# A change to a kernel

A Trainium2 kernel in raw Bass. Each change is traced through the code before it is run; then its result is given, and at the end why.

## The inputs

The reference program's inputs, by name, type and shape:

~~~text
x: float32 [12500, 64]
src: int32 [212500]
dst: int32 [212500]
edge_type_4: int32 [212500]
edge_weight: float32 [212500]
L0_gnn_W: float32 [4, 64, 64]
L0_gnn_b: float32 [4, 64]
L0_gnn_w_ih: float32 [192, 64]
L0_gnn_w_hh: float32 [192, 64]
L0_gnn_b_ih: float32 [192]
L0_gnn_b_hh: float32 [192]
L1_gnn_W1a: float32 [64, 128]
L1_gnn_b1a: float32 [128]
L1_gnn_W1b: float32 [128, 128]
L1_gnn_b1b: float32 [128]
L1_gnn_W2a: float32 [128, 128]
L1_gnn_b2a: float32 [128]
L1_gnn_W2b: float32 [128, 64]
L1_gnn_b2b: float32 [64]
L2_gnn_W: float32 [64, 64]
L2_gnn_b: float32 [64]
L2_gnn_gamma: float32 [64]
L2_gnn_beta: float32 [64]
L3_gnn_W_self: float32 [64, 64]
L3_gnn_b_self: float32 [64]
L3_gnn_W_neigh: float32 [64, 64]
L3_gnn_b_neigh: float32 [64]
~~~

## The kernel

This version passes the check below. Parts that the changes do not touch are left out, as marked.

~~~python
import concourse.bass as bass
from concourse import mybir
from contextlib import ExitStack
N = 12500
H = 64
E = 212500
K = 4
HID = 128
P = 128
NT = -(-N // P)
NP = NT * P
LAST = N - (NT - 1) * P
RING = 64
GROUP = 8
BLOCK = 32
TP = -(-E // (P * RING)) * RING
FULL = E // P
TR = TP // P
ROUNDS = TP // RING
OHS = 16
STEPS = 4
GIN1, GIN2, GCN, SAGE = 4, 5, 6, 7
PASSES = 8
EPS = 1e-5
CH = 14
NCH = NT // CH
NO_NODE = 20000
def build(nc, x, src, dst, edge_type, edge_weight, g_W, g_b, g_w_ih, g_w_hh, g_b_ih, g_b_hh,
          W1a, b1a, W1b, b1b, W2a, b2a, W2b, b2b, gcn_W, gcn_b, gamma, beta,
          W_self, b_self, W_neigh, b_neigh, out):
    fp32, bf16, i32 = mybir.dt.float32, mybir.dt.bfloat16, mybir.dt.int32
    ALU, ACT, AX = mybir.AluOpType, mybir.ActivationFunctionType, mybir.AxisListType
    ds = bass.ds
    typed = [nc.dram_tensor(f"typed_table{i}", [NP * K, 3 * H], bf16) for i in range(2)]
    gin1_table = nc.dram_tensor("gin1_table", [NP, 3 * H], bf16)
    gin2_table = nc.dram_tensor("gin2_table", [NP, 3 * HID], bf16)
    gcn_table = nc.dram_tensor("gcn_table", [NP, 3 * H], bf16)
    sage_table = nc.dram_tensor("sage_table", [NP, 3 * H], bf16)
    tables = [typed[0], typed[1], typed[0], typed[1], gin1_table, gin2_table, gcn_table, sage_table]
    def width(p):
        return HID if p == GIN2 else H
    ctx = ExitStack()
    with ctx:
        def sb(name, shape, dt):
            return ctx.enter_context(nc.sbuf_tensor(name, shape, dt))
        def bank(name):
            return ctx.enter_context(nc.psum_tensor(name, [P, 512], fp32))
        def sem(name):
            return ctx.enter_context(nc.semaphore(name))
        x_all = sb("x_all", [P, NT, H], fp32)
        h_all = sb("h_all", [P, NT, H], fp32)
        big = sb("big", [P, NT * P], fp32)
        ring = sb("ring", [P, RING * 3 * H], bf16)
        onehot = sb("onehot", [P, OHS, 3 * P], bf16)
        onehot_edge = sb("onehot_edge", [P, 3 * P], bf16)
        typed_idx = sb("typed_idx", [P, TP], i32)
        src_idx = sb("src_idx", [P, TP], i32)
        dst_f = sb("dst_f", [P, TP], fp32)
        w_f = sb("w_f", [P, TP], fp32)
        idx_stage = sb("idx_stage", [P, 2, BLOCK], i32)
        zeros = sb("zeros", [P, 3 * HID], bf16)
        ones_bf = sb("ones_bf", [P, 1], bf16)
        ones_row = sb("ones_row", [1, P], fp32)
        ones_mean = sb("ones_mean", [P, P], fp32)
        eps_col = sb("eps_col", [P, 1], fp32)
        iota_row = sb("iota_row", [P, P], fp32)
        iota_col = sb("iota_col", [P, 1], fp32)
        bound_col = sb("bound_col", [P, 1], fp32)
        ident = sb("ident", [P, P], fp32)
        pick_last = sb("pick_last", [P, NT], fp32)
        mask_last = sb("mask_last", [P, 1], fp32)
        node_ids = sb("node_ids", [P, P], fp32)
        open_col = sb("open_col", [P, 1], fp32)
        first_open = sb("first_open", [1, NT + 1], i32)
        count = sb("count", [P, NT], fp32)
        inv_count = sb("inv_count", [P, NT], fp32)
        deg_rsqrt = sb("deg_rsqrt", [P, NT], fp32)
        agg_sum = sb("agg_sum", [P, HID], fp32)
        aggT = sb("aggT", [H + 1, P], fp32)
        aggT_wide = sb("aggT_wide", [P, P], fp32)
        hT_cur = sb("hT_cur", [H + 1, P], fp32)
        hT_new = sb("hT_new", [H + 1, P], fp32)
# ... lines 83 to 119 left out
        ln_sum = sb("ln_sum", [P, CH], fp32)
        w_half = sb("w_half", [P, TP], bf16)
        raw = big[:, 0:7 * TP].rearrange("p (a n) -> p a n", a=7)
        raw_i = raw.bitcast(i32)
        raw_src, raw_dst, raw_type, raw_w_e = raw_i[:, 0, :], raw_i[:, 1, :], raw_i[:, 2, :], raw[:, 3, :]
        src_lin, typed_lin, dst_lin = raw[:, 4, :], raw[:, 5, :], raw[:, 6, :]
        featT = big[0:H, :]
        gin_h = big[:, :].rearrange("p (d f) -> p d f", f=HID)
        squares = big[:, 0:NT * H]
        w_parts = big[:, NT * H:NT * H + 3 * TP].rearrange("p (a n) -> p a n", a=3)
        below = h_all[0:NT, :, :].rearrange("p d f -> p (d f)")[:, 0:TP]
        ring_stage = ring[:, 0:2 * CH * 3 * H].rearrange("p (b d f) -> p b d f", b=2, d=CH)
        ps_agg, ps_count, ps_T, ps_gates = bank("ps_agg"), bank("ps_count"), bank("ps_T"), bank("ps_gates")
        ps_typed, ps_u, ps_v, ps_T2 = bank("ps_typed"), bank("ps_u"), bank("ps_v"), bank("ps_T2")
        loaded = sem("loaded")
        pads_set = sem("pads_set")
        consts_made = sem("consts_made")
        dve_consts = sem("dve_consts")
        w_turned = sem("w_turned")
        w_copied = sem("w_copied")
        edges_linear = sem("edges_linear")
        edges_turned = sem("edges_turned")
        edges_copied = sem("edges_copied")
        last_dst = sem("last_dst")
        open_counted = sem("open_counted")
        open_turned = sem("open_turned")
        open_ready = sem("open_ready")
        idx_staged = [sem(f"idx_staged{i}") for i in range(2)]
        pool_go = sem("pool_go")
        group_landed = [sem(f"group_landed{i}") for i in range(RING // GROUP)]
        gathered = sem("gathered")
        tile_used = sem("tile_used")
        onehot_ready = sem("onehot_ready")
        agg_ready = sem("agg_ready")
        sum_ready = sem("sum_ready")
        aggT_ready = sem("aggT_ready")
        aggT_copied = sem("aggT_copied")
        hT_cur_ready = sem("hT_cur_ready")
        gates_ready = sem("gates_ready")
        sig_ready = sem("sig_ready")
        cand_ready = sem("cand_ready")
# ... lines 161 to 205 left out
        EDGE_ROWS = E // TP
        EDGE_REST = E - EDGE_ROWS * TP
        LOADS = 4 * 3 + 2 + 25
        ALL_LOADED = 16 * LOADS
        @block.sync
        def _(sp):
            sp.wait_ge(pads_set, 2)
            for a, t in ((0, src), (1, dst), (2, edge_type), (3, edge_weight)):
                to = raw[:, 3, :] if a == 3 else raw_i[:, a, :]
                for r0, r1 in ((0, 112), (112, EDGE_ROWS)):
                    sp.dma_start(to[r0:r1, :], t[r0 * TP:r1 * TP].rearrange("(p n) -> p n", n=TP)
                                 ).then_inc(loaded, 16)
                sp.dma_start(to[EDGE_ROWS:EDGE_ROWS + 1, 0:EDGE_REST],
                             t[EDGE_ROWS * TP:E].rearrange("(p n) -> p n", p=1)).then_inc(loaded, 16)
            sp.dma_start(x_all[:, 0:NT - 1, :],
                         x[0:(NT - 1) * P, :].rearrange("(d p) f -> p d f", p=P)).then_inc(loaded, 16)
            sp.dma_start(x_all[0:LAST, NT - 1, :], x[(NT - 1) * P:N, :]).then_inc(loaded, 16)
            sp.wait_ge(edges_copied, TR)
            for p in range(PASSES):
                idx = typed_idx if p < STEPS else src_idx
                def stage_block(b, half):
                    sp.dma_start(idx_stage[:, half, :], idx[:, ds(b * BLOCK, BLOCK)]
                                 ).then_inc(idx_staged[half], 16)
                def relay(i, g):
                    sp.wait_ge(group_landed[g], (i + 1 + ROUNDS * p) * 16 * GROUP)
                    sp.sem_inc(gathered, GROUP)
                stage_block(0, 0)
                stage_block(1, 1)
                half = RING // GROUP // 2
                with sp.Fori(0, ROUNDS - 1) as i:
                    for g in range(half):
                        relay(i, g)
                    stage_block(i * 2 + 2, 0)
                    for g in range(half, 2 * half):
                        relay(i, g)
                    stage_block(i * 2 + 3, 1)
                for g in range(2 * half):
                    relay(ROUNDS - 1, g)
        @block.gpsimd
        def _(pool):
            nc.gpsimd.memset(raw_i[:, 0, :], 0)
            nc.gpsimd.memset(raw_i[:, 1, :], NO_NODE)
            nc.gpsimd.memset(raw_i[:, 2, :], 0)
            nc.gpsimd.memset(raw[:, 3, :], 0.0).then_inc(pads_set, 1)
            nc.gpsimd.memset(x_all[:, NT - 1, :], 0.0).then_inc(pads_set, 1)
            nc.gpsimd.iota(iota_row[:, :], pattern=[[1, P]], base=0, channel_multiplier=0,
                           allow_small_or_imprecise_dtypes=True)
            nc.gpsimd.iota(iota_col[:, :], pattern=[[0, 1]], base=0, channel_multiplier=1,
                           allow_small_or_imprecise_dtypes=True)
            nc.gpsimd.iota(bound_col[:, :], pattern=[[0, 1]], base=P, channel_multiplier=P,
                           allow_small_or_imprecise_dtypes=True)
            nc.gpsimd.memset(zeros[:, :], 0.0)
            nc.gpsimd.memset(ones_bf[:, :], 1.0)
            nc.gpsimd.memset(ones_row[:, :], 1.0)
            nc.gpsimd.memset(ones_mean[:, :], 1.0 / N)
            nc.gpsimd.memset(eps_col[:, :], EPS)
            nc.gpsimd.memset(first_open[:, 0:1], 0)
            nc.gpsimd.memset(gate_in_w[:, 3 * H:4 * H], 0.0)
            nc.gpsimd.memset(gate_h_w[:, 2 * H:3 * H], 0.0)
            nc.gpsimd.memset(agg_sum[:, :], 0.0)
            nc.gpsimd.memset(row_new[:, :], 0.0)
            pool.drain()
            for t in (aggT, hT_cur, hT_new):
                nc.gpsimd.memset(t[H:H + 1, :], 1.0)
            pool.drain().then_inc(consts_made, 1)
            for p in range(PASSES):
                F3 = 3 * width(p)
                slots = RING * H // width(p)
                if p < SAGE:
                    pool.wait_ge(table_written, 16 * NT * (p + 1))
                else:
                    for i in range(2):
                        pool.wait_ge(sage_written[i], 16 * len(range(i, NCH, 2)))
                pool.sem_inc(pool_go, 1)
                with pool.Fori(0, ROUNDS) as i:
                    for t in range(RING):
                        if t % BLOCK == 0:
                            pool.wait_ge(idx_staged[t // BLOCK], (i + 1 + ROUNDS * p) * 16)
                            pool.sem_inc(pool_go, 1)
                        if t % GROUP == 0:
                            pool.wait_ge(tile_used, i * RING + (FULL * p + t + GROUP + RING - slots))
                            pool.sem_inc(pool_go, 1)
                        s = t % slots
                        pool.indirect_dma_start(
                            out=ring[:, s * F3:(s + 1) * F3], out_offset=None, in_=tables[p].ap(),
                            in_offset=bass.IndirectOffsetOnAxis(
                                ap=idx_stage[:, t // BLOCK, t % BLOCK:t % BLOCK + 1], axis=0)
                        ).then_inc(group_landed[t // GROUP], 16)
        @block.tensor
        def _(pe):
# ... lines 296 to 306 left out
            pe.wait_ge(edges_linear, 1)
            turn = [ps_u, ps_v]
            for j in range(TR):
                if j >= 2:
                    pe.wait_ge(edges_copied, j - 1)
                for a, t in enumerate((src_lin, typed_lin, dst_lin, raw_w_e)):
                    last = nc.tensor.transpose(turn[j % 2][:, a * P:(a + 1) * P], t[:, j * P:(j + 1) * P],
                                               ident[:, :])
                last.then_inc(edges_turned, 1)
            pe.wait_ge(edges_copied, TR)
            q = TP // 4
            for c, b in enumerate((ps_u, ps_v, ps_typed, ps_T2)):
                last = nc.tensor.matmul(b[0:NT, 0:q], pick_last[:, :], dst_f[:, c * q:(c + 1) * q],
                                        start=True, stop=True)
            last.then_inc(last_dst, 1)
            pe.wait_ge(open_counted, 1)
            nc.tensor.matmul(ps_count[0:1, 0:NT], open_col[0:NT, :], ident[0:NT, 0:NT],
                             start=True, stop=True).then_inc(open_turned, 1)
            pe.wait_ge(w_copied, 1)
            def typed_rows(p, d):
                pe.wait_ge(row_ready, NT * (p + 1) + 1 + d)
                nc.tensor.transpose(ps_T2[:, 0:P], row_new[:, :], ident[:, :]).then_inc(rowT_ready, 1)
                pe.wait_ge(rowT_copied, NT * (p + 1) + 1 + d)
                nc.tensor.matmul(ps_typed[:, 0:K * H], hT_new[:, :], typed_w[:, :],
                                 start=True, stop=True).then_inc(typed_ready, 1)
            with pe.Fori(0, NT) as d:
                typed_rows(-1, d)
            pe.wait_ge(open_ready, 1)
            for p in range(PASSES):
                F3 = 3 * width(p)
                slots = RING * H // width(p)
                parts = 3 if p == SAGE else 1
                def tile_product(onehots, t, last):
                    rows_t = ring[:, ds((t % slots) * F3, F3)]
                    for a in range(parts):
                        oh = onehots[:, a * P:(a + 1) * P] if isinstance(onehots, bass.AP) else onehots(a)
                        if p == 0:
                            nc.tensor.matmul(ps_count[:, 0:1], oh, ones_bf[:, :], start=False, stop=last)
                        ins = nc.tensor.matmul(ps_agg[:, 0:F3], oh, rows_t, start=False,
                                               stop=last and a == parts - 1)
                    return ins
                def node_tile(d):
                    lo = pe.value_load(first_open[0:1, ds(d, 1)], min_val=0, max_val=FULL)
                    hi = pe.value_load(first_open[0:1, ds(d + 1, 1)], min_val=0, max_val=FULL)
                    nc.tensor.matmul(ps_agg[:, 0:F3], zeros[:, 0:P], zeros[:, 0:F3], start=True, stop=False)
                    if p == 0:
                        nc.tensor.matmul(ps_count[:, 0:1], zeros[:, 0:P], zeros[:, 0:1], start=True, stop=False)
                    with pe.If(lo < hi):
                        with pe.Fori(lo, hi) as t:
                            pe.wait_ge(onehot_ready, t + d + (1 + (FULL + NT) * p))
                            pe.wait_ge(gathered, t + (1 + TP * p))
                            slot = (t % OHS) * 3 * P
                            flat = onehot[:, :, :].rearrange("p s n -> p (s n)")
                            tile_product(lambda a: flat[:, ds(slot + a * P, P)], t, False
                                         ).then_inc(tile_used, 1)
                    pe.wait_ge(onehot_ready, hi + d + (1 + (FULL + NT) * p))
                    pe.wait_ge(gathered, hi + (1 + TP * p))
                    tile_product(lambda a: onehot_edge[:, a * P:(a + 1) * P], hi, True).then_inc(agg_ready, 1)
                    here = NT * p + 1
                    if p == SAGE:
                        pe.wait_ge(x_cur_ready, d + 1)
                        nc.tensor.transpose(ps_T2[:, 0:P], row_new[:, :], ident[:, :]).then_inc(xT_ready, 1)
                    pe.wait_ge(sum_ready, here + d)
                    nc.tensor.transpose(ps_T[:, 0:P], agg_sum[:, :], ident[:, :]).then_inc(aggT_ready, 1)
                    if p < STEPS:
                        pe.wait_ge(hT_cur_ready, here + d)
                        nc.tensor.matmul(ps_gates[:, 0:4 * H], hT_cur[:, :], gate_h_w[:, :],
                                         start=True, stop=False)
                        pe.wait_ge(aggT_copied, here + d)
                        nc.tensor.matmul(ps_gates[:, 0:4 * H], aggT[:, :], gate_in_w[:, :],
                                         start=False, stop=True).then_inc(gates_ready, 1)
                        if p < STEPS - 1:
                            typed_rows(p, d)
                    elif p in (GIN1, GIN2):
                        base = NT * (p - GIN1) + 1
                        pe.wait_ge(aggT_copied, here + d)
                        if p == GIN1:
                            nc.tensor.matmul(ps_u[:, 0:P], w1a[:, :], aggT[0:H, :],
                                             start=True, stop=True).then_inc(u_ready, 1)
                        else:
                            nc.tensor.matmul(ps_u[:, 0:P], w2a[:, :], aggT_wide[:, :],
                                             start=True, stop=True).then_inc(u_ready, 1)
                        pe.wait_ge(u_copied, base + d)
                        O = HID if p == GIN1 else H
                        nc.tensor.matmul(ps_v[:, 0:O], uT[:, :], (w1b if p == GIN1 else w2b)[:, :],
                                         start=True, stop=False)
                        nc.tensor.matmul(ps_v[:, 0:O], ones_row[:, :], b1b_row if p == GIN1 else b2b_row,
                                         start=False, stop=True).then_inc(v_ready, 1)
                    elif p == GCN:
                        pe.wait_ge(aggT_copied, here + d)
                        nc.tensor.matmul(ps_u[:, 0:H], aggT[0:H, :], gcn_w[:, :],
                                         start=True, stop=True).then_inc(o_ready, 1)
                    else:
                        pe.wait_ge(xT_copied, d + 1)
                        nc.tensor.matmul(ps_v[:, 0:H], hT_new[0:H, :], self_wT[:, :], start=True, stop=False)
                        nc.tensor.matmul(ps_v[:, 0:H], ones_row[:, :], b_self_row, start=False, stop=False)
                        nc.tensor.matmul(ps_v[:, 0:H], ones_row[:, :], b_neigh_row, start=False, stop=True)
                        pe.wait_ge(aggT_copied, here + d)
                        nc.tensor.matmul(ps_u[:, 0:H], aggT[0:H, :], neigh_wT[:, :],
                                         start=True, stop=True).then_inc(o_ready, 1)
                if p < SAGE:
                    with pe.Fori(0, NT) as d:
# ... lines 409 to 413 left out
                if p == GCN:
                    h_flat = h_all[:, :, :].rearrange("p d f -> p (d f)")
                    for ready, data, bk, done in ((bn_masked, h_flat, ps_v, bn_mean),
                                                  (bn_squared, squares, ps_u, bn_var)):
                        pe.wait_ge(ready, 1)
                        for c in range(0, NT * H, 512):
                            n = min(512, NT * H - c)
                            last = nc.tensor.matmul(bk[:, 0:n], ones_mean[:, :], data[:, c:c + n],
                                                    start=c == 0, stop=c + 512 >= NT * H)
                        last.then_inc(done, 1)
        @block.scalar
        def _(act):
# ... lines 426 to 444 left out
            for to, frm in pieces:
                act.dma_start(to, frm).then_inc(loaded, 16)
            for to, frm in ((gcn_b_all, gcn_b), (gamma_all, gamma), (beta_all, beta)):
                act.dma_start(to[:, :], frm.rearrange("(o n) -> o n", o=1).to_broadcast([P, H])
                              ).then_inc(loaded, 16)
            assert len(pieces) + 3 + 12 + 2 == LOADS, len(pieces)
            def split_and_store(p, d, source, groups, W, table_rows):
                at = NT * (p + 1) + d
                hi, mid = stage_parts(groups, W)[0:2]
                if not (isinstance(at, int) and at == 0):
                    act.wait_ge(table_written, at * 16)
                act.activation(hi, source, ACT.Copy).then_inc(hi_ready, 1)
                act.wait_ge(rest_ready, at + 1)
                act.activation(mid, rest[:, 0:groups * W].rearrange("p (k w) -> p k w", k=groups), ACT.Copy
                               ).then_inc(mid_ready, 1)
                act.wait_ge(lo_ready, at + 1)
                act.dma_start(table_rows, stage_flat[:, 0:3 * W * groups]).then_inc(table_written, 16)
            stage_flat = stage[:, :, :].rearrange("p k n -> p (k n)")
            def stage_parts(groups, W):
                v = stage_flat[:, 0:3 * W * groups].rearrange("p (k a w) -> p k a w", k=groups, a=3)
                return [v[:, :, a, :] for a in range(3)]
            def typed_rows(p, d):
                at = NT * (p + 1) + 1
                act.wait_ge(rowT_ready, at + d)
                act.activation(hT_new[0:H, :], ps_T2[0:H, 0:P], ACT.Copy).then_inc(rowT_copied, 1)
                act.activation(featT[:, ds(d * P, P)], ps_T2[0:H, 0:P], ACT.Copy)
                act.wait_ge(typed_ready, at + d)
                to = typed[(p + 1) % 2].ap().rearrange("(n k) f -> n (k f)", k=K)[ds(d * P, P), :]
                split_and_store(p, d, ps_typed[:, 0:K * H].rearrange("p (k w) -> p k w", k=K), K, H, to)
# ... lines 474 to 477 left out
            def layernorm_root(k, d):
                act.wait_ge(var_ready, NT * k + 1 + d)
                act.activation(std[:, 0:1], moments[:, 1:2], ACT.Sqrt, bias=eps_col[:, :]).then_inc(std_ready, 1)
            for p in range(PASSES):
# ... lines 482 to 485 left out
                def node_tile(d):
                    if p < STEPS:
                        act.activation(hT_cur[0:H, :], featT[:, ds(d * P, P)], ACT.Copy
                                       ).then_inc(hT_cur_ready, 1)
                    if p == SAGE:
                        act.wait_ge(xT_ready, d + 1)
                        act.activation(hT_new[0:H, :], ps_T2[0:H, 0:P], ACT.Copy).then_inc(xT_copied, 1)
                    act.wait_ge(aggT_ready, here + d)
                    if p == GIN2:
                        act.activation(aggT_wide[:, :], ps_T[:, 0:P], ACT.Copy).then_inc(aggT_copied, 1)
                    else:
                        act.activation(aggT[0:H, :], ps_T[0:H, 0:P], ACT.Copy).then_inc(aggT_copied, 1)
                    if p < STEPS:
                        act.wait_ge(gates_ready, here + d)
                        act.activation(gates[:, :], ps_gates[:, 0:2 * H], ACT.Sigmoid).then_inc(sig_ready, 1)
                        act.wait_ge(cand_ready, here + d)
                        act.activation(cand_act[:, :], cand[:, :], ACT.Tanh).then_inc(tanh_ready, 1)
                        if p < STEPS - 1:
                            typed_rows(p, d)
                        else:
                            layernorm_root(0, d)
                            act.wait_ge(source_ready, d + 1)
                            split_and_store(p, d, row_new[:, 0:H].rearrange("p (k w) -> p k w", k=1), 1, H,
                                            gin1_table.ap()[ds(d * P, P), :])
                    elif p in (GIN1, GIN2):
                        base = NT * (p - GIN1) + 1
                        act.wait_ge(u_ready, base + d)
                        act.activation(uT[:, :], ps_u[:, 0:P], ACT.Relu,
                                       bias=(b1a_col if p == GIN1 else b2a_col)[:, :]).then_inc(u_copied, 1)
                        act.wait_ge(v_ready, base + d)
                        if p == GIN1:
                            act.activation(row_new[:, :], ps_v[:, 0:HID], ACT.Relu).then_inc(v_copied, 1)
                            act.drain()
                            split_and_store(p, d, row_new[:, :].rearrange("p (k w) -> p k w", k=1), 1, HID,
                                            gin2_table.ap()[ds(d * P, P), :])
                        else:
                            act.activation(v_row[:, :], ps_v[:, 0:H], ACT.Relu).then_inc(v_copied, 1)
                            layernorm_root(1, d)
                            act.wait_ge(source_ready, NT + 1 + d)
                            split_and_store(p, d, row_new[:, 0:H].rearrange("p (k w) -> p k w", k=1), 1, H,
                                            gcn_table.ap()[ds(d * P, P), :])
                    elif p == GCN:
                        act.wait_ge(o_biased, d + 1)
                        act.activation(h_all[:, ds(d, 1), :].rearrange("p o f -> p (o f)"), o_row[:, :], ACT.Relu
                                       ).then_inc(relu_done, 1)
                    else:
                        layernorm_root(2, d)
                        act.wait_ge(out_ready, d + 1)
                        if isinstance(d, int):
                            act.dma_start(out[d * P:N, :], out_row[0:LAST, :]).then_inc(out_written, 16)
                        else:
                            act.dma_start(out[ds(d * P, P), :], out_row[:, :]).then_inc(out_written, 16)
                        act.wait_ge(out_written, d * 16 + 16)
                if p < SAGE:
# ... lines 540 to 546 left out
                if p == GCN:
                    h_flat = h_all[:, :, :].rearrange("p d f -> p (d f)")
                    act.wait_ge(bn_centred, 1)
                    act.activation(squares, h_flat, ACT.Square).then_inc(bn_squared, 1)
                    act.wait_ge(bn_var_copied, 1)
                    act.activation(var_all[:, :], var_all[:, :], ACT.Sqrt, bias=eps_col[:, :]).then_inc(bn_std, 1)
                    for c in range(NCH):
                        hc = h_all[:, c * CH:(c + 1) * CH, :]
                        sq = squares.rearrange("p (d f) -> p d f", f=H)[:, c * CH:(c + 1) * CH, :]
                        xc = x_all[:, c * CH:(c + 1) * CH, :]
# ... lines 557 to 564 left out
                            act.wait_ge(sage_written[c % 2], 16 * (c // 2))
                        act.activation(st[:, :, 0:H], xc, ACT.Copy).then_inc(ch_hi, 1)
                        act.wait_ge(ch_rest, c + 1)
                        act.activation(st[:, :, H:2 * H], sq, ACT.Copy).then_inc(ch_mid, 1)
                        act.wait_ge(ch_lo, c + 1)
                        act.dma_start(sage_table.ap()[c * CH * P:(c + 1) * CH * P, :]
                                      .rearrange("(d p) f -> p d f", p=P), st).then_inc(sage_written[c % 2], 16)
        @block.vector
        def _(dve):
            dve.sem_inc(tile_used, RING)
            dve.wait_ge(consts_made, 1)
            v = nc.vector
            v.tensor_scalar(ident[:, :], iota_row[:, :], iota_col[:, :], None, ALU.is_equal)
            v.tensor_scalar(pick_last[:, :], iota_col[:, :].to_broadcast([P, NT]), float(P - 1), None, ALU.is_equal)
            v.tensor_scalar(mask_last[:, :], iota_col[:, :], float(LAST), None, ALU.is_lt)
            dve.drain().then_inc(dve_consts, 1)
            dve.wait_ge(loaded, ALL_LOADED)
            v.scalar_tensor_tensor(out=typed_lin, in0=raw_src, scalar=float(K), in1=raw_type, op0=ALU.mult, op1=ALU.add)
            v.tensor_copy(src_lin, raw_src)
            v.tensor_copy(dst_lin, raw_dst).then_inc(edges_linear, 1)
            dve.wait_ge(w_turned, 1)
            v.tensor_copy(typed_w[0:H, :], ps_T[0:H, 0:2 * P])
            v.tensor_copy(gate_in_w[0:H, 0:3 * H], ps_T[0:H, 2 * P:2 * P + 3 * H])
# ... lines 588 to 590 left out
            v.tensor_copy(neigh_wT[:, :], ps_gates[0:H, 3 * P:3 * P + H]).then_inc(w_copied, 1)
            turn = [ps_u, ps_v]
            for j in range(TR):
                dve.wait_ge(edges_turned, j + 1)
                for a, to in enumerate((src_idx, typed_idx, dst_f, w_f)):
                    last = v.tensor_copy(to[:, :].rearrange("e (p j) -> e j p", j=TR)[:, j, :],
                                         turn[j % 2][:, a * P:(a + 1) * P])
                last.then_inc(edges_copied, 1)
            dve.wait_ge(last_dst, 1)
            q = TP // 4
            for c, b in enumerate((ps_u, ps_v, ps_typed, ps_T2)):
                v.tensor_scalar(below[:, c * q:(c + 1) * q], b[0:NT, 0:q], bound_col[0:NT, :], None, ALU.is_lt)
            dve.drain()
            v.reduce_sum(open_col[0:NT, :], below, axis=AX.X).then_inc(open_counted, 1)
            dve.wait_ge(open_turned, 1)
            v.tensor_copy(first_open[0:1, 1:NT + 1], ps_count[0:1, 0:NT]).then_inc(open_ready, 1)
            dve.wait_ge(open_ready, 1)
            stage_flat = stage[:, :, :].rearrange("p k n -> p (k n)")
            def split(p, d, source, groups, W):
                at = NT * (p + 1) + 1
                parts = stage_flat[:, 0:3 * W * groups].rearrange("p (k a w) -> p k a w", k=groups, a=3)
                r = rest[:, 0:groups * W].rearrange("p (k w) -> p k w", k=groups)
                dve.wait_ge(hi_ready, at + d)
                v.tensor_tensor(r, source, parts[:, :, 0, :], ALU.subtract).then_inc(rest_ready, 1)
                dve.wait_ge(mid_ready, at + d)
                v.tensor_tensor(parts[:, :, 2, :], r, parts[:, :, 1, :], ALU.subtract).then_inc(lo_ready, 1)
            def typed_rows(p, d):
                split(p, d, ps_typed[:, 0:K * H].rearrange("p (k w) -> p k w", k=K), K, H)
            def tile(t, d):
                return t[:, ds(d, 1), :].rearrange("p o f -> p (o f)")
            def first_state(d):
                v.tensor_copy(row_new[:, 0:H], tile(x_all, d)).then_inc(row_ready, 1)
                v.tensor_copy(tile(h_all, d), tile(x_all, d))
                typed_rows(-1, d)
            with dve.Fori(0, NT) as d:
                first_state(d)
            def layernorm(k, d, to):
                dve.drain()
                v.bn_stats(stats6[:, :], y_row[:, :])
                dve.drain()
                v.bn_aggr(moments[:, :], stats6[:, :]).then_inc(var_ready, 1)
                dve.wait_ge(std_ready, NT * k + 1 + d)
                v.reciprocal(rstd[:, :], std[:, 0:1])
                dve.drain()
                return v.tensor_scalar(to, y_row[:, :], moments[:, 0:1], rstd[:, :], ALU.subtract, ALU.mult)
            for p in range(PASSES):
                W = width(p)
                if p == 1:
                    v.tensor_scalar(inv_count[:, :], count[:, :], 1.0, None, ALU.max)
                    v.tensor_scalar(std[:, :], count[:, :], 1.0, 1.0, ALU.add, ALU.max).then_inc(deg_ready, 1)
                    dve.drain()
                    v.reciprocal(inv_count[:, :], inv_count[:, :])
                    dve.wait_ge(deg_root, 1)
                    v.reciprocal(deg_rsqrt[:, :], deg_rsqrt[:, :])
                if p == GCN:
                    dve.drain()
                    left = w_parts[:, 2, :]
                    v.tensor_copy(left, w_f[:, :])
                    dve.drain()
                    for a in range(2):
                        v.tensor_copy(w_half[:, :], left)
                        dve.drain()
                        v.tensor_copy(w_parts[:, a, :], w_half[:, :])
                        dve.drain()
                        v.tensor_tensor(left, left, w_parts[:, a, :], ALU.subtract)
                        dve.drain()
                v.tensor_scalar(node_ids[:, :], iota_row[:, :], float(P), None, ALU.subtract)
                dve.drain()
                def make_onehot(to, t):
                    if p < SAGE:
                        return v.tensor_scalar(to(0), node_ids[:, :], dst_f[:, ds(t, 1)], None, ALU.is_equal)
                    for a in range(3):
                        last = v.tensor_scalar(to(a), node_ids[:, :], dst_f[:, ds(t, 1)],
                                               w_parts[:, a, :][:, ds(t, 1)], ALU.is_equal, ALU.mult)
                    return last
                def node_tile(d):
                    lo = dve.value_load(first_open[0:1, ds(d, 1)], min_val=0, max_val=FULL)
                    hi = dve.value_load(first_open[0:1, ds(d + 1, 1)], min_val=0, max_val=FULL)
                    v.tensor_scalar(node_ids[:, :], node_ids[:, :], float(P), None, ALU.add)
                    if p == SAGE:
                        v.tensor_copy(row_new[:, 0:H], tile(x_all, d)).then_inc(x_cur_ready, 1)
                    dve.drain()
                    flat = onehot[:, :, :].rearrange("p s n -> p (s n)")
                    with dve.If(lo < hi):
                        with dve.Fori(lo, hi) as t:
                            dve.wait_ge(tile_used, t + (FULL * p + RING - OHS + 1))
                            slot = (t % OHS) * 3 * P
                            make_onehot(lambda a: flat[:, ds(slot + a * P, P)], t).then_inc(onehot_ready, 1)
                    make_onehot(lambda a: onehot_edge[:, a * P:(a + 1) * P], hi).then_inc(onehot_ready, 1)
                    here = NT * p + 1
                    dve.wait_ge(agg_ready, here + d)
                    if p == 0:
                        v.tensor_copy(count[:, ds(d, 1)], ps_count[:, 0:1])
                    v.tensor_copy(agg_sum[:, 0:W], ps_agg[:, 2 * W:3 * W])
                    dve.drain()
                    v.tensor_tensor(agg_sum[:, 0:W], ps_agg[:, W:2 * W], agg_sum[:, 0:W], ALU.add)
                    dve.drain()
                    last = v.tensor_tensor(agg_sum[:, 0:W], ps_agg[:, 0:W], agg_sum[:, 0:W], ALU.add)
                    if p in (GIN1, GIN2):
                        dve.drain()
                        last = v.tensor_tensor(agg_sum[:, 0:W], agg_sum[:, 0:W],
                                               tile(x_all if p == GIN1 else gin_h, d), ALU.add)
                    if p == GCN:
                        dve.drain()
                        last = v.scalar_tensor_tensor(out=agg_sum[:, 0:H], in0=tile(x_all, d),
                                                      scalar=deg_rsqrt[:, ds(d, 1)], in1=agg_sum[:, 0:H],
                                                      op0=ALU.mult, op1=ALU.add)
                    last.then_inc(sum_ready, 1)
                    if p < STEPS:
                        dve.wait_ge(sig_ready, here + d)
                        v.tensor_tensor(cand[:, :], gates[:, 0:H], ps_gates[:, 3 * H:4 * H], ALU.mult)
                        dve.drain()
                        v.tensor_tensor(cand[:, :], cand[:, :], ps_gates[:, 2 * H:3 * H], ALU.add
                                        ).then_inc(cand_ready, 1)
                        dve.wait_ge(tanh_ready, here + d)
# ... lines 706 to 759 left out
                if p == GCN:
                    def fold(to, bk):
                        return v.tensor_reduce(out=to, in_=bk[:, :].rearrange("p (g c) -> p c g", g=8),
                                               axis=AX.X, op=ALU.add)
                    def over(t, n):
                        return t[:, :].rearrange("p (o f) -> p o f", o=1).to_broadcast([P, n, H])
                    def mask():
                        return v.tensor_scalar(h_all[:, NT - 1, :], h_all[:, NT - 1, :], mask_last[:, :], None,
                                               ALU.mult)
# ... lines 769 to 775 left out
                    dve.wait_ge(bn_var, 1)
                    fold(var_all[:, :], ps_u).then_inc(bn_var_copied, 1)
                    dve.wait_ge(bn_std, 1)
                    v.reciprocal(var_all[:, :], var_all[:, :])
# ... lines 780 to 782 left out
                    for c in range(NCH):
# ... lines 784 to 787 left out
                        def per_node(t):
                            return t[:, 0:CH].rearrange("p (d o) -> p d o", o=1).to_broadcast([P, CH, H])
# ... lines 790 to 798 left out
                        dve.drain()
                        v.tensor_tensor(hc, hc, per_node(ln_sum), ALU.subtract).then_inc(ch_centred, 1)
                        dve.wait_ge(ch_squared, c + 1)
                        v.reduce_sum(ln_sum[:, :], sq, axis=AX.X).then_inc(ch_var, 1)
                        dve.wait_ge(ch_std, c + 1)
                        v.reciprocal(ln_sum[:, :], std[:, 0:CH])
                        dve.drain()
                        v.tensor_tensor(xc, hc, per_node(ln_sum), ALU.mult).then_inc(ch_done, 1)
                        dve.wait_ge(ch_hi, c + 1)
                        v.tensor_tensor(sq, xc, st[:, :, 0:H], ALU.subtract).then_inc(ch_rest, 1)
                        dve.wait_ge(ch_mid, c + 1)
                        v.tensor_tensor(st[:, :, 2 * H:3 * H], sq, st[:, :, H:2 * H], ALU.subtract
                                        ).then_inc(ch_lo, 1)
_INS = ['x', 'src', 'dst', 'edge_type_4', 'edge_weight', 'L0_gnn_W', 'L0_gnn_b', 'L0_gnn_w_ih', 'L0_gnn_w_hh',
# ... lines 813 to 815 left out
def kernel(**inputs):
# ... lines 817 to 822 left out
    for name in _INS:
        a = _np.ascontiguousarray(inputs[name])
        arrays[f"in_{name}"] = a
        args.append(nc.dram_tensor(f"in_{name}", a.shape, _mybir.dt.from_np(a.dtype), kind="ExternalInput").ap())
    out = nc.dram_tensor("out_0", (N, H), _mybir.dt.float32, kind="ExternalOutput").ap()
# ... lines 828 to 831 left out
~~~

## The check

Each version is built for the chip and then run in the instruction-level simulator with its race detector on. The run must end, and the outputs must be finite and agree with the reference within bounds. A version can fail by a data race, a semaphore race, a deadlock, NaN or inf, wrong values, a read of memory that it has not written, or a refusal by the build. The simulator fills memory that was never written with NaN and refuses most reads of bytes that still belong to an earlier tile.

## Change 1, to the kernel above

~~~diff
--- before.py
+++ after.py
@@ -14,10 +14,11 @@
 GROUP = 8
 BLOCK = 32
 TP = -(-E // (P * RING)) * RING
-FULL = E // P
+B = 4
+FULL = E // (P * B)
 TR = TP // P
 ROUNDS = TP // RING
-OHS = 16
+OHS = 12
 STEPS = 4
 GIN1, GIN2, GCN, SAGE = 4, 5, 6, 7
 PASSES = 8
@@ -51,8 +52,8 @@
         h_all = sb("h_all", [P, NT, H], fp32)
         big = sb("big", [P, NT * P], fp32)
         ring = sb("ring", [P, RING * 3 * H], bf16)
-        onehot = sb("onehot", [P, OHS, 3 * P], bf16)
-        onehot_edge = sb("onehot_edge", [P, 3 * P], bf16)
+        onehot = sb("onehot", [P, OHS * B * P], bf16)
+        onehot_edge = sb("onehot_edge", [P, 3 * B * P], bf16)
         typed_idx = sb("typed_idx", [P, TP], i32)
         src_idx = sb("src_idx", [P, TP], i32)
         dst_f = sb("dst_f", [P, TP], fp32)
@@ -70,6 +71,9 @@
         pick_last = sb("pick_last", [P, NT], fp32)
         mask_last = sb("mask_last", [P, 1], fp32)
         node_ids = sb("node_ids", [P, P], fp32)
+        iota_bf = sb("iota_bf", [P, P], bf16)
+        tile_base = sb("tile_base", [P, 1], fp32)
+        dst_rel = sb("dst_rel", [P, B], fp32)
         open_col = sb("open_col", [P, 1], fp32)
         first_open = sb("first_open", [1, NT + 1], i32)
         count = sb("count", [P, NT], fp32)
@@ -127,7 +131,7 @@
         gin_h = big[:, :].rearrange("p (d f) -> p d f", f=HID)
         squares = big[:, 0:NT * H]
         w_parts = big[:, NT * H:NT * H + 3 * TP].rearrange("p (a n) -> p a n", a=3)
-        below = h_all[0:NT, :, :].rearrange("p d f -> p (d f)")[:, 0:TP]
+        below = h_all[0:NT, :, :].rearrange("p d f -> p (d f)")[:, 0:TP // B]
         ring_stage = ring[:, 0:2 * CH * 3 * H].rearrange("p (b d f) -> p b d f", b=2, d=CH)
         ps_agg, ps_count, ps_T, ps_gates = bank("ps_agg"), bank("ps_count"), bank("ps_T"), bank("ps_gates")
         ps_typed, ps_u, ps_v, ps_T2 = bank("ps_typed"), bank("ps_u"), bank("ps_v"), bank("ps_T2")
@@ -148,7 +152,7 @@
         pool_go = sem("pool_go")
         group_landed = [sem(f"group_landed{i}") for i in range(RING // GROUP)]
         gathered = sem("gathered")
-        tile_used = sem("tile_used")
+        batch_used = sem("batch_used")
         onehot_ready = sem("onehot_ready")
         agg_ready = sem("agg_ready")
         sum_ready = sem("sum_ready")
@@ -228,7 +232,7 @@
                                  ).then_inc(idx_staged[half], 16)
                 def relay(i, g):
                     sp.wait_ge(group_landed[g], (i + 1 + ROUNDS * p) * 16 * GROUP)
-                    sp.sem_inc(gathered, GROUP)
+                    sp.sem_inc(gathered, GROUP // B)
                 stage_block(0, 0)
                 stage_block(1, 1)
                 half = RING // GROUP // 2
@@ -283,7 +287,8 @@
                             pool.wait_ge(idx_staged[t // BLOCK], (i + 1 + ROUNDS * p) * 16)
                             pool.sem_inc(pool_go, 1)
                         if t % GROUP == 0:
-                            pool.wait_ge(tile_used, i * RING + (FULL * p + t + GROUP + RING - slots))
+                            pool.wait_ge(batch_used, i * (RING // B)
+                                         + (FULL * p + (t + GROUP + RING - slots) // B))
                             pool.sem_inc(pool_go, 1)
                         s = t % slots
                         pool.indirect_dma_start(
@@ -314,11 +319,9 @@
                                                ident[:, :])
                 last.then_inc(edges_turned, 1)
             pe.wait_ge(edges_copied, TR)
-            q = TP // 4
-            for c, b in enumerate((ps_u, ps_v, ps_typed, ps_T2)):
-                last = nc.tensor.matmul(b[0:NT, 0:q], pick_last[:, :], dst_f[:, c * q:(c + 1) * q],
-                                        start=True, stop=True)
-            last.then_inc(last_dst, 1)
+            nc.tensor.matmul(ps_typed[0:NT, 0:TP // B], pick_last[:, :],
+                             dst_f[:, :].rearrange("e (g b) -> e b g", b=B)[:, B - 1, :],
+                             start=True, stop=True).then_inc(last_dst, 1)
             pe.wait_ge(open_counted, 1)
             nc.tensor.matmul(ps_count[0:1, 0:NT], open_col[0:NT, :], ident[0:NT, 0:NT],
                              start=True, stop=True).then_inc(open_turned, 1)
@@ -336,14 +339,15 @@
                 F3 = 3 * width(p)
                 slots = RING * H // width(p)
                 parts = 3 if p == SAGE else 1
-                def tile_product(onehots, t, last):
-                    rows_t = ring[:, ds((t % slots) * F3, F3)]
-                    for a in range(parts):
-                        oh = onehots[:, a * P:(a + 1) * P] if isinstance(onehots, bass.AP) else onehots(a)
+                oh_slots = OHS // parts
+                def batch_product(onehots, g, last):
+                    row0 = (g % (slots // B)) * (B * F3)
+                    for k in range(parts * B):
+                        end = last and k == parts * B - 1
                         if p == 0:
-                            nc.tensor.matmul(ps_count[:, 0:1], oh, ones_bf[:, :], start=False, stop=last)
-                        ins = nc.tensor.matmul(ps_agg[:, 0:F3], oh, rows_t, start=False,
-                                               stop=last and a == parts - 1)
+                            nc.tensor.matmul(ps_count[:, 0:1], onehots(k), ones_bf[:, :], start=False, stop=end)
+                        ins = nc.tensor.matmul(ps_agg[:, 0:F3], onehots(k), ring[:, ds(row0 + (k % B) * F3, F3)],
+                                               start=False, stop=end)
                     return ins
                 def node_tile(d):
                     lo = pe.value_load(first_open[0:1, ds(d, 1)], min_val=0, max_val=FULL)
@@ -352,16 +356,15 @@
                     if p == 0:
                         nc.tensor.matmul(ps_count[:, 0:1], zeros[:, 0:P], zeros[:, 0:1], start=True, stop=False)
                     with pe.If(lo < hi):
-                        with pe.Fori(lo, hi) as t:
-                            pe.wait_ge(onehot_ready, t + d + (1 + (FULL + NT) * p))
-                            pe.wait_ge(gathered, t + (1 + TP * p))
-                            slot = (t % OHS) * 3 * P
-                            flat = onehot[:, :, :].rearrange("p s n -> p (s n)")
-                            tile_product(lambda a: flat[:, ds(slot + a * P, P)], t, False
-                                         ).then_inc(tile_used, 1)
+                        with pe.Fori(lo, hi) as g:
+                            pe.wait_ge(onehot_ready, g + d + (1 + (FULL + NT) * p))
+                            pe.wait_ge(gathered, g + (1 + TP // B * p))
+                            slot = (g % oh_slots) * (parts * B * P)
+                            batch_product(lambda k: onehot[:, ds(slot + k * P, P)], g, False
+                                          ).then_inc(batch_used, 1)
                     pe.wait_ge(onehot_ready, hi + d + (1 + (FULL + NT) * p))
-                    pe.wait_ge(gathered, hi + (1 + TP * p))
-                    tile_product(lambda a: onehot_edge[:, a * P:(a + 1) * P], hi, True).then_inc(agg_ready, 1)
+                    pe.wait_ge(gathered, hi + (1 + TP // B * p))
+                    batch_product(lambda k: onehot_edge[:, k * P:(k + 1) * P], hi, True).then_inc(agg_ready, 1)
                     here = NT * p + 1
                     if p == SAGE:
                         pe.wait_ge(x_cur_ready, d + 1)
@@ -571,10 +574,11 @@
                                       .rearrange("(d p) f -> p d f", p=P), st).then_inc(sage_written[c % 2], 16)
         @block.vector
         def _(dve):
-            dve.sem_inc(tile_used, RING)
+            dve.sem_inc(batch_used, RING // B)
             dve.wait_ge(consts_made, 1)
             v = nc.vector
             v.tensor_scalar(ident[:, :], iota_row[:, :], iota_col[:, :], None, ALU.is_equal)
+            v.tensor_copy(iota_bf[:, :], iota_row[:, :])
             v.tensor_scalar(pick_last[:, :], iota_col[:, :].to_broadcast([P, NT]), float(P - 1), None, ALU.is_equal)
             v.tensor_scalar(mask_last[:, :], iota_col[:, :], float(LAST), None, ALU.is_lt)
             dve.drain().then_inc(dve_consts, 1)
@@ -597,9 +601,7 @@
                                          turn[j % 2][:, a * P:(a + 1) * P])
                 last.then_inc(edges_copied, 1)
             dve.wait_ge(last_dst, 1)
-            q = TP // 4
-            for c, b in enumerate((ps_u, ps_v, ps_typed, ps_T2)):
-                v.tensor_scalar(below[:, c * q:(c + 1) * q], b[0:NT, 0:q], bound_col[0:NT, :], None, ALU.is_lt)
+            v.tensor_scalar(below, ps_typed[0:NT, 0:TP // B], bound_col[0:NT, :], None, ALU.is_lt)
             dve.drain()
             v.reduce_sum(open_col[0:NT, :], below, axis=AX.X).then_inc(open_counted, 1)
             dve.wait_ge(open_turned, 1)
@@ -655,28 +657,44 @@
                         v.tensor_tensor(left, left, w_parts[:, a, :], ALU.subtract)
                         dve.drain()
                 v.tensor_scalar(node_ids[:, :], iota_row[:, :], float(P), None, ALU.subtract)
+                v.memset(tile_base[:, :], -float(P))
                 dve.drain()
-                def make_onehot(to, t):
+                parts = 3 if p == SAGE else 1
+                oh_slots = OHS // parts
+                def make_onehots(to, g):
                     if p < SAGE:
-                        return v.tensor_scalar(to(0), node_ids[:, :], dst_f[:, ds(t, 1)], None, ALU.is_equal)
-                    for a in range(3):
-                        last = v.tensor_scalar(to(a), node_ids[:, :], dst_f[:, ds(t, 1)],
-                                               w_parts[:, a, :][:, ds(t, 1)], ALU.is_equal, ALU.mult)
+                        return v.tensor_tensor(to(0, B).rearrange("p (b n) -> p b n", b=B),
+                                               node_ids[:, :].rearrange("p (o n) -> p o n", o=1).to_broadcast([P, B, P]),
+                                               dst_f[:, ds(g * B, B)].rearrange("p (b o) -> p b o", o=1
+                                                                                ).to_broadcast([P, B, P]),
+                                               ALU.is_equal)
+                    v.tensor_scalar(dst_rel[:, :], dst_f[:, ds(g * B, B)], tile_base[:, :], None, ALU.subtract)
+                    dve.drain()
+                    for k in range(parts * B):
+                        last = v.tensor_scalar(to(k, 1), iota_bf[:, :], dst_rel[:, k % B:k % B + 1],
+                                               w_parts[:, k // B, :][:, ds(g * B + k % B, 1)],
+                                               ALU.is_equal, ALU.mult)
                     return last
                 def node_tile(d):
                     lo = dve.value_load(first_open[0:1, ds(d, 1)], min_val=0, max_val=FULL)
                     hi = dve.value_load(first_open[0:1, ds(d + 1, 1)], min_val=0, max_val=FULL)
-                    v.tensor_scalar(node_ids[:, :], node_ids[:, :], float(P), None, ALU.add)
                     if p == SAGE:
+                        v.tensor_scalar(tile_base[:, :], tile_base[:, :], float(P), None, ALU.add)
                         v.tensor_copy(row_new[:, 0:H], tile(x_all, d)).then_inc(x_cur_ready, 1)
-                    dve.drain()
-                    flat = onehot[:, :, :].rearrange("p s n -> p (s n)")
+                    else:
+                        v.tensor_scalar(node_ids[:, :], node_ids[:, :], float(P), None, ALU.add)
+                    dve.drain()
                     with dve.If(lo < hi):
-                        with dve.Fori(lo, hi) as t:
-                            dve.wait_ge(tile_used, t + (FULL * p + RING - OHS + 1))
-                            slot = (t % OHS) * 3 * P
-                            make_onehot(lambda a: flat[:, ds(slot + a * P, P)], t).then_inc(onehot_ready, 1)
-                    make_onehot(lambda a: onehot_edge[:, a * P:(a + 1) * P], hi).then_inc(onehot_ready, 1)
+                        with dve.Fori(lo, hi) as g:
+                            if p == SAGE:
+                                dve.drain()
+                            dve.wait_ge(batch_used, g + (FULL * p + RING // B - oh_slots + 1))
+                            slot = (g % oh_slots) * (parts * B * P)
+                            make_onehots(lambda k, n: onehot[:, ds(slot + k * P, n * P)], g
+                                         ).then_inc(onehot_ready, 1)
+                    if p == SAGE:
+                        dve.drain()
+                    make_onehots(lambda k, n: onehot_edge[:, k * P:(k + n) * P], hi).then_inc(onehot_ready, 1)
                     here = NT * p + 1
                     dve.wait_ge(agg_ready, here + d)
                     if p == 0:
~~~

### Trace

1. The diff, in order.
- Constants: B=4, FULL = 212500//512 = 415, OHS=12. TP = 26*64 = 1664, NT=98, ROUNDS=26 and TR=13 are unchanged.
- `onehot` becomes flat [P, 6144] bf16, and `onehot_edge` becomes [P, 1536] bf16.
- New tiles: `iota_bf`, `tile_base`, `dst_rel`.
- `below` narrows to 416 columns.
- `tile_used` becomes `batch_used`; `gathered` now rises by 2 per group.
- Pool wait restated in batches.
- `last_dst`: one matmul into `ps_typed` replaces four into four banks.
- PE: `tile_product` becomes `batch_product`, and the loop variable is a batch g.
- DVE: initial credit 16, `iota_bf` copy, one `below` op, `make_onehots`, new drains for SAGE.

2. Space. `onehot` was 16*384*2 = 12288 bytes and is 6144*2 = 12288 now. `onehot_edge` goes from 768 to 3072 bytes. The new tiles add 256+4+16. Growth is about 2.6 KiB. The printed tiles sum to about 176 KB of roughly 208 KiB, and the tiles in lines 83 to 119 are not shown, so no total can be formed.

3. Does `first_open` count batches correctly? `dst_f.rearrange("e (g b) -> e b g", b=B)[:, B - 1, :]` picks tiles 3, 7, ..., 1663, which is 416 columns. `pick_last` takes partition 127, the last edge of each batch. The output is ps_typed[0:98, 0:416], 1664 bytes of a 2048-byte bank, and the operand steps are along the free dimension. Batch 415 covers edges 212480 to 212991; its last entry is the pad 20000, above 12544, so first_open[98] = 415 = FULL. `max_val=FULL` holds.

4. Did removing three matmuls remove a wait? `pe.wait_ge(edges_copied, TR)` still precedes the read of `dst_f`. `v.tensor_scalar(below, ...)` follows `last_dst`, and PE rewrites `ps_typed` only after `open_counted`, which comes after the drain and `reduce_sum`. h_all is next written in `first_state`, after `open_turned`. Nothing is left unordered there.

5. The edge batch. For node tile d the loop covers lo..hi-1, and batch hi is multiplied through `onehot_edge`. With hi=415, `dst_f[:, ds(g * B, B)]` reads columns 1660..1663 of 1664. Batch hi is used again as lo of d+1, where other node ids match, so each edge is added exactly once; pads match no node.

6. `gathered`: one pass adds 26*8*2 = 416. PE waits `g + (1 + TP // B * p)`, which parses as 1 + g + 416p. For g=0 the first group gives 2; for g=1 the same 2 suffice, since tiles 0..7 are batches 0 and 1. At hi=415 the wait is 416, the whole pass. Relays run in group order on one queue, each after the full 16*8 of its own group semaphore.

7. Ring reuse. With 64 slots and F3=192, `row0 = (g % 16) * 768`; tile 4g+k has slot (4g+k)%64, the same bytes. The end is 15*768+768 = 12288, the ring width. GIN2 has 32 slots and F3=384: (g%8)*1536, ending at 12288 too. The pool wait at i=1, t=0 is 16+2 = 18; the credit is 16, so two batches must be used, namely the owners of slots 0..7. For GIN2 at i=0, t=32 the wait is 415*5+18, again two used. At i=25, t=56 it is 416 (424 in GIN2) plus 415p, while the pass can reach 431+415p.
Question: at a pass boundary, i=0 and t=0 of pass p+1 ask only for 401 used batches of pass p. Can batch 401 or 415 still be read? The earlier `pool.wait_ge(table_written, 16 * NT * (p + 1))`, or both `sage_written` waits, need every node tile of the previous pass finished. That closes it.

8. Deadlock. Edge batch hi needs tiles up to 4hi+3, whose group ends at most at 4hi+8. The pool needs hi-14 used batches (hi-6 in GIN2), and hi are already used when PE waits. DVE's wait for loop batch g needs g-oh_slots+1 used, which PE can supply from one-hots already made.

9. One-hot slots. For p<SAGE, `slot = (g % 12) * 512`, ending at 6144. For SAGE, oh_slots=4 and `slot = (g % 4) * 1536`, also ending at 6144. DVE waits `g + (FULL*p + 16 - oh_slots + 1)`: with g=12 and p=0 that is 17, so batch 0 has been used. In SAGE with g=4 it is 17 past the 415p base, again one batch. The slot layout changes between GCN and SAGE only after DVE has passed the last `agg_ready`. `onehot_ready` gains one per batch and one per edge: 513 per pass, matching `(FULL + NT) * p`. The modulus 12 is not a power of two, unlike 16, 64 and 32; how the builder lowers it is not shown.

10. `make_onehots` for p<SAGE. Output [P,4,128] bf16; in0 is node_ids broadcast over b; in1 is four dst columns broadcast over n. All are in SBUF from partition 0, so the quadrants agree. node_ids starts at iota-128 and rises by 128 per node with a drain after. Block k holds tile 4g+k, and PE reads onehots(k) with ring row k. The four blocks come from one instruction with one increment.

11. SAGE. `tile_base` is memset to -128, drained, then raised to 0 at d=0. `dst_rel` = dst - 128d in fp32. `iota_bf` holds 0..127, exact in bf16, written after `consts_made` and followed by a drain. Block k takes part k//4 and tile k%4; PE uses `ring[:, ds(row0 + (k % B) * F3, F3)]` with the same k.
Is `dst_rel` rewritten while still read? The Trainium skill's Vector engine page warns that consecutive Vector operations do not protect a read after a write without something between. Here `dve.drain()` stands between the `dst_rel` write and its twelve readers, another opens each loop trip, and another precedes the edge call. The next node drains after its `tile_base` add. Both hazards are covered.

12. Accumulation. `ps_agg` and `ps_count` are still opened by zero products with start=True, in separate banks. All later products use start=False, as the skill's PSUM page requires of one group. The edge product ends with `agg_ready` on its final matmul, after the count product in issue order, and TensorE matmuls complete in program order according to the TensorE page.

13. Register use. SAGE now has twelve one-hot offsets and twelve weight offsets per loop body, against three of each before. The register limit is not shown. The peeled calls in lines 409 to 413 are left out; with d an int, the printed sums remain valid.

14. Weighing: slots, counts, waits and layouts agree at the first, middle and last trips. The riskiest new access is the repeated rewrite of `dst_rel`, closed by the `dve.drain()` at the head of the loop and the one before the edge call. The remaining doubt is the builder's handling of `g % 12` and the larger number of dynamic offsets. The forecast is a pass.

Verdict before the run: it passes the check (chance of passing: 80 in 100).

### Result

The version passed the check.

## Why change 1 passed

A near version failed with a data race:

~~~text
RaceCondition: Single-core race (core 0)
WRITE(ring) without proper synchronization with prior op READ(ring) which is PE instruction #262, but this WRITE is only synchronized with PE instructions through #258. The current op is SDMA packets on SWDGE queue 0 (qPoolDynamic) engines 0,1,2,3,4,5,6,7,8,9,10,11,12,13,14,15 (#64 on engine 0).
Prior Instruction I-2736 :  PE Matmult out=[dt.float32@ps_agg_set:[[512, 128], [1, 192]]] in=[dt.bfloat16@ring_set:R[PE_tmp_2734][[12288, 128], [1, 192]], dt.bfloat16@onehot_set:R[PE_tmp_2725][[6144, 128], [1, 128]]] start_tensor_calc=False stop_tensor_calc=False tile_size=(128, 128) tile_position=(0, 0) 
[cut]
~~~

From that version to this one:

~~~diff
--- before.py
+++ after.py
@@ -575,5 +575,5 @@
         @block.vector
         def _(dve):
-            dve.sem_inc(batch_used, RING)
+            dve.sem_inc(batch_used, RING // B)
             dve.wait_ge(consts_made, 1)
             v = nc.vector
@@ -687,8 +687,12 @@
                     with dve.If(lo < hi):
                         with dve.Fori(lo, hi) as g:
+                            if p == SAGE:
+                                dve.drain()
                             dve.wait_ge(batch_used, g + (FULL * p + RING // B - oh_slots + 1))
                             slot = (g % oh_slots) * (parts * B * P)
                             make_onehots(lambda k, n: onehot[:, ds(slot + k * P, n * P)], g
                                          ).then_inc(onehot_ready, 1)
+                    if p == SAGE:
+                        dve.drain()
                     make_onehots(lambda k, n: onehot_edge[:, k * P:(k + n) * P], hi).then_inc(onehot_ready, 1)
                     here = NT * p + 1
~~~

The tightest place is the starting credit of `batch_used`. With these waits it must not exceed the 64-slot ring's capacity in batches: 64 one-tile slots at 4 tiles per batch is 16, which `dve.sem_inc(batch_used, RING // B)` gives. Pool's wait at i=1, t=0 is 16 + (0+8)//4 = 18, so slots 0 to 7 are refilled only after PE has finished batches 0 and 1.

The near version gave 64, the tile count, to a semaphore that counts batches. The same wait of 18 was then met at once, and in a 64-slot pass nothing made Pool wait for PE until i=4, t=0 asked for 66. The message shows this: a gather's WRITE to `ring` is not ordered after PE Matmult I-2736. That matmul reads 192 columns at a register offset with a one-hot from `onehot_set`, so it is a loop batch product of a pass with F3=192. The deciding rule, credit no more than the capacity that its waits assume, in the unit counted, comes from the code.

By the same count DVE's wait of g+5 would have passed for the first 60 batches over 12 one-hot slots; no message names that pair.

The SAGE drains also differ. They order the `dst_rel` rewrite, which the message does not touch; their absence alone was not run.

On a chip. No chip run of this version is shown, and a pass in the simulator leaves that open.

The trace in hindsight. The forecast was right. Step 7 decided it: with credit 16 the wait of 18 means two used batches, the exact point the near version broke; step 9 does the same count for the one-hots. Step 7 has one false count: "i=0 and t=0 of pass p+1 ask only for 401 used batches". That holds for 64 slots; entering GIN2 the wait adds (8+32)//4 = 10, so 409 are required. Its closing by `table_written` stands. Step 14 calls the `dst_rel` rewrite the riskiest access, but the near run broke at the credit. The pass settles, for this build, the doubts over `g % 12` in step 9, registers in step 13 and space in step 2. Step 2 left the total open and step 13 rested partly on left-out lines. Step 2 also slips on a unit: its growth of 2304 + 276 = 2580 bytes is 2.6 KB, or about 2.5 KiB.

To carry over. When a change makes a reuse semaphore count batches instead of tiles, restate its initial credit in batches too, and check that the first wait that reuses a slot exceeds that credit.
